# A change to a kernel

A Trainium2 kernel in raw Bass. Each change is traced through the code before it is run; then its result is given, and at the end why.

## The inputs

From the reference program:

~~~python
kernel_name = 'mk_seq_postln_d2_jaxref_r8_61a16f'
~~~

The reference program's inputs, by name, type and shape:

~~~text
L0_attn_hidden_states: float32 [4, 1024, 128]
L0_attn_Wq: float32 [128, 128]
L0_attn_Wk: float32 [128, 128]
L0_attn_Wv: float32 [128, 128]
L0_attn_conv_q: float32 [128, 4]
L0_attn_conv_k: float32 [128, 4]
L0_attn_conv_v: float32 [128, 4]
L0_attn_Wb: float32 [4, 128]
L0_attn_Wmix: float32 [4, 128]
L0_attn_norm_w: float32 [32]
L0_attn_Wo: float32 [128, 128]
L0_ffn_router_w: float32 [8, 128]
L0_ffn_w1: float32 [8, 256, 128]
L0_ffn_w2: float32 [8, 128, 256]
L1_attn_a_param: float32 [128]
L1_attn_w_in: float32 [8, 16, 16]
L1_attn_w_a: float32 [8, 16, 16]
L1_ffn_w1_w: float32 [512, 128]
L1_ffn_w1_s: float32 [512]
L1_ffn_w2_w: float32 [512, 128]
L1_ffn_w2_s: float32 [512]
L1_ffn_h1_w: float32 [512, 512]
L1_ffn_h1_s: float32 [512]
L1_ffn_h2_w: float32 [512, 512]
L1_ffn_h2_s: float32 [512]
L1_ffn_w3_w: float32 [128, 512]
L1_ffn_w3_s: float32 [128]
~~~

## The kernel

This version passes the check below. Parts that the changes do not touch are left out, as marked.

~~~python
from contextlib import ExitStack
import numpy as np
import concourse.bass as bass
import concourse.mybir as mybir
from concourse.alu_op_type import AluOpType as ALU
F32 = mybir.dt.float32
F32R = mybir.dt.float32r
U32 = mybir.dt.uint32
ACT = mybir.ActivationFunctionType
AX = mybir.AxisListType
B, L, D = 4, 1024, 128
NH, DK, C = 4, 32, 32
TOK = 128
NT = L // TOK
W = B * TOK
CN = TOK // C
CT = B * CN
NC = NT * CT
TAPS = 4
HALO = TAPS - 1
E, HID = 8, 256
HC = HID // 128
FF = 512
FC = FF // 128
LN_EPS, RMS_EPS, L2_EPS = 1e-5, 1e-5, 1e-6
WF = 2 * FF + 2 * FC * FF + FC * 128
WM = 2 * E * HID
PIECE = 512
NPIECE = (WM + WF) // PIECE
PIECES = ((0, 1), (2, 3), (4, 5), (6, 7, 8), (9, 10, 11), (12,), (13, 14, 15), (16, 17, 18))
PIECE_BUF = tuple(p % 2 for p in range(NPIECE))
LEAD = 5
SK, SQ, SV, SATT, SKT, SVT = range(6)
NPACK = 6
C_ID, C_MEAN, C_HEAD, C_CAUSAL, C_EYE, C_SEL = 0, 128, 256, 384, 416, 448
N_CONST = C_SEL + E
V_S1, V_S2, V_HS1, V_HS2, V_S3, V_NORM, V_AP = 0, 4, 8, 12, 16, 17, 18
V_EPS, V_L2E, N_VEC = 19, 20, 21
def build(nc, io):
    ctx = ExitStack()
    with ctx:
        top = [(nc.sbuf_base + 63) // 64 * 64]
        def cols(shape):
            n = 4
            for d in shape[1:]:
                n *= d
            return (n + 31) // 32 * 32
        def over(name, shape, dt, at):
            return nc.alloc_sbuf_tensor_at(name, shape, dt, offset=at)
        def sb(name, shape, dt=F32):
            at = top[0]
            top[0] += cols(shape)
            return over(name, shape, dt, at)
        def ps(name):
            return ctx.enter_context(nc.psum_tensor(name, [128, 512], F32))
        def sem(name):
            return ctx.enter_context(nc.semaphore(name))
        cst = sb("cst", [128, N_CONST])
        vec = sb("vec", [128, N_VEC])
        ident = cst[:, C_ID:C_ID + 128]
        mean_w = cst[:, C_MEAN:C_MEAN + 128]
        head_w = cst[:, C_HEAD:C_HEAD + 128]
        causal = cst[:, C_CAUSAL:C_CAUSAL + 32]
        eye = cst[:, C_EYE:C_EYE + 32]
        centre_w = sb("centre_w", [128, 128])
        sel = sb("sel", [128, E], F32R)
        s3row = sb("s3row", [128, 128]); wsum = sb("wsum", [128, 24])
        wsm = sb("wsm", [128, 5, 128])
        wr = sb("wr", [128, E])
        beta_tok = sb("beta_tok", [128, NC])
        lg = sb("lg", [128, B, E]); mx = sb("mx", [128, B, 8]); mi = sb("mi", [128, B, 8], U32)
        mf = sb("mf", [128, B, 2]); gw = sb("gw", [128, B, 2]); gt2 = sb("gt2", [128, B, 2, E])
        gate = sb("gate", [128, B, E]); iota = sb("iota", [128, E])
# ... lines 74 to 97 left out
        texp = sb("texp", [128, 2, B, NH, C])
        spread = sb("spread", [128, 8, NH, C])
        sexp = sb("sexp", [128, B, NH, DK])
# ... lines 101 to 116 left out
        i1 = at_wfl
        kkp = over("kkp", [128, 2 * CT, C], F32, at_fa)
        apm02 = over("apm", [128, C, C], F32, at_fa + 4096)
        apms = [apm02, over("apm1", [128, C, C], F32, at_wfl - 4 * WF + 8192), apm02, over("apm3", [128, C, C], F32, at_xth)]
        tpms = [over("tpm", [128, C, C], F32, at_fa + 8192), over("tpm3", [128, C, C], F32, at_xs)]
        ttps = [over("ttp", [128, 2 * CT, C], F32, at_fa + 12288), over("ttp3", [128, 2 * CT, C], F32, at_xth)]
        ws.append(over("ws1", [128, PIECE], F32, temps + 6144))
        bank = [ps(f"bank{i}") for i in range(8)]
        xsh = [xth, over("xth1", [128, B, TOK + HALO], F32R, temps)]
        xsl = [xtl, over("xtl1", [128, B, TOK + HALO], F32R, temps + 2112)]
        pk1, pk2 = (over(n, [128, CT, NPACK, C], F32, at) for n, at in (("pk1", i1), ("pk2", at_fb)))
        pks = [pk, pk1, pk2, pk1] + [pk2] * 4
        kq = [[a1[:, :], a2[:, :]], [over(n, [128, W], F32, at_fb + 12288 + 2048 * i)[:, :] for i, n in enumerate(("k1", "q1"))]]
        squ = [[a3[:, :], a4[:, :]], [hf[:, 0, :], hf[:, 1, :]]]
        btanh = [a5[:, :], yg[:, 0, :]]
        btran = [oT[:, :], yg[:, 1, :]]
        kspread = [[spread[:, :, :, :], texp[:, :, :, :, :].rearrange("p s b h c -> p (s b) h c")],
                   [gb[:, :, :].rearrange("p s (g h c) -> p (s g) h c", h=NH, c=C),
                    over("spread1", [128, 8, NH, C], F32, at_fb + 12288)[:, :, :, :]]]
        O_G, O_U, O_H1, O_H2, O_W3 = 0, FF, 2 * FF, 2 * FF + FC * FF, 2 * FF + 2 * FC * FF
        O_UP, O_DN = 0, E * HID
        NM = WM // PIECE
        def up_or_down(p):
            return (O_DN + p * PIECE) % WM
        def dense_part(p):
            return O_W3 if p == NM else 3072 + (p - NM - 1) * PIECE if p < NM + 5 else (p - NM - 5) * PIECE
        def buf_of(p):
            return ws[PIECE_BUF[p]]
        def loaded(p):
            return S[f"ws_in{PIECE_BUF[p]}"], 16 * (PIECE_BUF[:p].count(PIECE_BUF[p]) + 1)
        CENTRED = tuple(range((WM - O_DN) // PIECE)) + (NM,)
        def part_of(p, moe, ff):
            o = up_or_down(p) if p < NM else dense_part(p)
            return (moe if p < NM else ff)[:, o:o + PIECE]
        def high_of(p):
            return part_of(p, wmh, wfh)
        def low_of(p):
            return part_of(p, wml, wfl)
# ... lines 155 to 161 stand in the diff
            mixl_done mix_act mix_o o_ready osq_done oss_done ors_done og_done wo_done x1_hi
            r_done lg_ready tk1 tk2 tk3 tk4 tk5 th_done tk6 tk7 gate_ready gtp_done gt_hi gt_ready
            gbp_done gb_ready up_done gelu_done hi1 lo0 lo1 dn_done yg_ready acc_ready
            lru_proj lru_t lru_a lru_m lru_l lru_mult lru_gx lru_b lru_scan hst_ready x3_hi x3_ready
            g_done u_done g_act glu_f glu_hi fa_ready h1_done h1_act h1_hi fb_ready h2_done h2_act h2_hi f2_ready
            w3_done out_stored""".split()
        S = {n: sem(n) for n in names}
        for n in "1234":
            for k in ("d", "sq", "var", "rs", "x"):
                S[k + n] = sem(f"ln{n}_{k}")
        S["y3"], S["mu3"] = sem("ln3_y"), sem("ln3_mu")
        START = """m2_done wu_ready qp_step os_done s_ready o_copied x1 d2
            dn_done lo0 lo1 gelu_done yg_ready acc_ready gb_ready w3_done gt_ready rs3 d3 lg_ready mix_act
            hst_ready out_stored fa_ready h1_done h2_done fb_ready x4 o_ready rs4 d4 x3_ready
            g_act glu_f""".split()
        CREDIT = {n: 1 for n in START}
        def after(name, n):
            return S[name], n + CREDIT.get(name, 0)
        block = ctx.enter_context(nc.Block())
        V, A, P, G = nc.vector, nc.scalar, nc.tensor, nc.gpsimd
        def rep(ap, axis, n):
            shape = list(ap.shape)
            shape[axis] = n
            return ap.broadcast_to(shape)
        def heads(n):
            return rep(cst[:, C_HEAD:C_HEAD + 128].rearrange("p (o h c) -> p o h c", o=1, h=NH), 1, n)
        def f32(ap):
            return ap.bitcast(F32)
        def by_seq(ap):
            return ap.rearrange("p (b n) -> p b n", b=B)
        LN_EXP, LN, SILU = "natural_log_exp_and_others", "natural_log", "silu_and_others"
        def by_chunk(ap):
            return ap.rearrange("p (c i) -> p c i", c=CT)
        def need(eng, name, n):
            if n > 0:
                eng.wait_ge(S[name], n)
        def slot(t):
            return 1 if t % 2 == 0 or t >= LEAD else 0
# ... lines 200 to 238 left out
        def _(sp):
# ... lines 240 to 253 left out
            def load_xs(t):
                need(sp, "beta_proj", t)
# ... lines 256 to 262 left out
            def store_pack(t):
                c0 = 0
                need(sp, "kt_done", t + 1)
                need(sp, "vt_done", t + 1)
                if t > LEAD:
# ... lines 268 to 270 left out
                    sp.dma_start(io["pack"][:, t * CT:t * CT + c0, :, :], pks[t][:, 0:c0, 1:, :])\
# ... lines 272 to 274 left out
                sp.dma_start(io["pack"][:, t * CT + c0:(t + 1) * CT, :, :], pks[t][:, c0:, 1:, :])\
# ... lines 276 to 323 left out
            def dense(m, a, f, inv=0):
                if isinstance(m, int) and m == 0:
# ... lines 326 to 331 left out
            def tails(f, m, a, l, inv=0):
                if a is not None and (not isinstance(a, int) or a < NT - 1):
                    if isinstance(a, int) and a == 3:
# ... lines 335 to 341 left out
        def _(pe):
# ... lines 343 to 345 left out
                mm(out, wh, xl, start=start, stop=False)
                mm(out, wl, xh, start=False, stop=False)
                return mm(out, wh, xh, start=False, stop=stop)
            def flat(ap):
                return ap.rearrange("p h c -> p (h c)")
            def beta(t):
                pe.wait_ge(S["xs_in"], 16 * t + 16)
                if t < LEAD:
                    need(pe, "bt_ready", t)
                elif t != LEAD + 1:
                    need(pe, "gram_read", 2 * t)
                    if t == NT - 1:
                        pe.wait_ge(*after("gb_ready", E))
                mm(by_seq(bank[beta_bank(t)][:, :]), wsm[:, 0, :], xs[:, :, HALO:HALO + TOK]).then_inc(S["beta_proj"], 1)
            def project(t, m):
                pe.wait_ge(S["xt_ready"], t + 1)
                if t < LEAD:
                    need(pe, "qkv_act", 3 * (t - 1) + m + 1)
                elif m < 2:
                    need(pe, "rs_ln", 2 * (t - 1) + m + 1)
                    if t == NT - 1:
                        pe.wait_ge(*after("gelu_done", 3 * E))
                elif t != LEAD + 1:
                    need(pe, "gram_read", 2 * (t - 1) + 1)
                    if t == NT - 1:
                        pe.wait_ge(*after("yg_ready", E))
                o = project_bank(t, m)
                xh, xl = xsh[x_slot(t)], xsl[x_slot(t)]
                for k in range(TAPS):
                    i = mm3(by_seq(bank[o][:, :]), wtaph[:, m, k, :], wtapl[:, m, k, :],
                            xh[:, :, k:k + TOK], xl[:, :, k:k + TOK], start=k == 0, stop=k == TAPS - 1)
                i.then_inc(S["qkv_proj"], 1)
            def squares(t):
                for m in range(2):
                    pe.wait_ge(S["sq_done"], 2 * t + m + 1)
                    if t > 1:
                        need(pe, "rs_ln", 2 * (t - 1) + m + 1)
# ... lines 383 to 389 stand in the diff
                if t >= LEAD and t != LEAD + 1:
                    pe.wait_ge(*((S["bt_ready"], t + 1) if g else (S["qkv_act"], 3 * t + 3)))
                for c in range(8):
                    i = mm(bank[6 + g][:, c * 64:(c + 1) * 64], flat(kspread[slot(t)][g][:, c, :, :]),
                           flat(pks[t][:, g * 8 + c, SK:SQ + 1, :]))
                i.then_inc(S["gram_done"], 1)
            pe.wait_ge(S["w_in"], 32)
            pe.wait_ge(S["wtap_done"], 1)
            beta(0)
            for m in range(3):
                project(0, m)
            pe.wait_ge(S["cst_in"], 16)
            mm(bank[6][:, 0:D], vec[:, V_S3:V_S3 + 1].broadcast_to([128, 128]), ident).then_inc(S["s3_row"], 1)
            pe.wait_ge(S["s3_read"], 1)
            squares(0)
            beta(1)
            project(1, 0)
            project(1, 1)
            squares(1)
            project(1, 2)
            beta(2)
            project(2, 0)
            gram(0, 0)
            gram(0, 1)
            project(2, 1)
            gram(1, 0)
            gram(1, 1)
            project(2, 2)
            for t in range(2, LEAD):
                squares(t)
                if t + 1 < LEAD:
                    beta(t + 1)
                    for m in range(3):
                        project(t + 1, m)
                gram(t, 0)
                gram(t, 1)
            pe.wait_ge(S["s_zero"], 1)
            pe.wait_ge(S["fw_in"], 32)
            pe.wait_ge(S["qkv_act"], 3 * LEAD)
# ... lines 429 to 568 left out
            def dense(m, a, f, inv=0):
                if a is not None:
                    pe.wait_ge(*after("lg_ready", a))
                    if isinstance(m, int) and m == 0:
                        pe.wait_ge(S["qkv_act"], 3 * (LEAD + 2))
                        pe.wait_ge(S["bt_ready"], LEAD + 2)
                    delta_wu(a, 0)
                if isinstance(m, int) and m in (0, 1):
                    pe.wait_ge(S["ws_lo"], WM // PIECE)
                    pe.wait_ge(S["rs_ln"], 2 * (LEAD + 2 + m))
                for e in range(E):
                    if m is not None:
                        up(m, e)
                        if isinstance(m, int) and m in (0, 1) and e == 0:
# ... lines 583 to 627 left out
            def tails(f, m, a, l, inv=0):
                if f is not None:
                    last = f + 2 if m is not None else NT
                    if isinstance(f, int) and f == 0:
# ... lines 632 to 686 left out
        def _(act):
# ... lines 688 to 691 left out
            def heads_in(t, m):
                s, p = slot(t), last_in(slot, t)
                act.wait_ge(S["qkv_proj"], 3 * t + m + 1)
# ... lines 695 to 698 left out
                if m < 2:
                    need(act, "kq_done", 2 * p + 2)
                    need(act, "gram_done", 2 * p + 2)
                    A.activation(kq[s][m], bk[:, :], ACT.Silu).then_inc(S["qkv_act"], 1)
                    act.wait_ge(S["qkv_act"], 3 * t + m + 1)
                    A.activation(squ[s][m], kq[s][m], ACT.Square).then_inc(S["sq_done"], 1)
                else:
                    need(act, "pk_stored", 16 * last_in(pack_slot, t))
                    A.activation(pks[t][:, :, SV, :], by_chunk(bk[:, :]), ACT.Silu).then_inc(S["qkv_act"], 1)
            def beta_in(t):
                act.wait_ge(S["beta_proj"], t + 1)
                need(act, "beta_tmp", last_in(slot, t) + 1)
                if t == NT - 1:
                    act.wait_ge(*after("d2", 1))
                A.activation(btanh[slot(t)], bank[beta_bank(t)][:, :], ACT.Tanh, scale=0.5).then_inc(S["bt_ready"], 1)
            def norms_ln(t):
                s = slot(t)
                for m in range(2):
                    act.wait_ge(S["ss_done"], 2 * t + m + 1)
                    A.activation(squ[s][m], bank[squares_bank(t) + m][:, :], ACT.Ln, bias=l2e).then_inc(S["rs_ln"], 1)
            def norms_exp(t):
                s = slot(t)
                for m in range(2):
                    act.wait_ge(S["rs_ln"], 2 * t + m + 1)
                    A.activation(squ[s][m], squ[s][m], ACT.Exp, scale=-0.5).then_inc(S["rs_act"], 1)
            def key_spread(t, g):
                s, p = slot(t), last_in(slot, t)
                act.wait_ge(S["kq_done"], 2 * t + 1 + g)
                need(act, "gram_done", 2 * p + g + 1)
                for h in range(NH):
                    i = A.activation(kspread[s][g][:, :, h, :], pks[t][:, g * 8:(g + 1) * 8, SK, :], ACT.Copy,
                                     scale=head_w[:, h * DK:h * DK + 1])
                i.then_inc(S["kexp_done"], 1)
            act.wait_ge(S["w_in"], 32)
            for m in range(3):
                heads_in(0, m)
            beta_in(0)
            heads_in(1, 0)
            heads_in(1, 1)
            beta_in(1)
            A.preload_act_table_set(LN_EXP)
            norms_ln(0)
            norms_ln(1)
            norms_exp(0)
            norms_exp(1)
# ... lines 744 to 752 stand in the diff
                    heads_in(t, m)
                beta_in(t)
                A.preload_act_table_set(LN_EXP)
                norms_ln(t)
                norms_exp(t)
                key_spread(t, 0)
                key_spread(t, 1)
            def square(n, t, src, dst):
                act.wait_ge(*after("d" + n, t + 1))
                A.activation(dst[:, :], src[:, :], ACT.Square).then_inc(S["sq" + n], 1)
            def rstd_ln(n, t, bk, dst):
                act.wait_ge(S["var" + n], t + 1)
                A.activation(dst[:, :], bank[bk][:, :], ACT.Ln, bias=eps).then_inc(S["rs" + n], 1)
            def rstd_exp(n, t, dst):
                act.wait_ge(*after("rs" + n, 2 * t + 1) if n in "34" else (S["rs" + n], 2 * t + 1))
                A.activation(dst[:, :], dst[:, :], ACT.Exp, scale=-0.5).then_inc(S["rs" + n], 1)
            def mix_tanh(a):
                act.wait_ge(S["mixl_done"], a + 1)
                act.wait_ge(*after("x1", a))
                A.activation(a4[:, :], bank[3][:, :], ACT.Tanh, scale=0.5).then_inc(S["mix_act"], 1)
            def head_squares(a):
                act.wait_ge(*after("o_ready", a + 1))
                A.activation(a2[:, :], a1[:, :], ACT.Square).then_inc(S["osq_done"], 1)
            def head_ln(a):
                act.wait_ge(S["oss_done"], a + 1)
                A.activation(a5[:, :], bank[2][:, :], ACT.Ln, scale=1.0 / DK, bias=eps).then_inc(S["ors_done"], 1)
            def head_exp(a):
                act.wait_ge(S["ors_done"], 2 * a + 1)
                A.activation(a5[:, :], a5[:, :], ACT.Exp, scale=-0.5).then_inc(S["ors_done"], 1)
            def attention_square(a):
                act.wait_ge(S["wo_done"], a + 1)
                A.activation(a2[:, :], bank[3][:, :], ACT.Square).then_inc(S["sq1"], 1)
            def lru_tanh(m):
                act.wait_ge(S["x2"], m + 1)
                act.wait_ge(S["lru_proj"], 2 * m + 1)
                A.activation(m1[:, :], bank[0][:, :], ACT.Tanh, scale=0.5).then_inc(S["lru_t"], 1)
                act.wait_ge(S["lru_proj"], 2 * m + 2)
                A.activation(m2[:, :], bank[1][:, :], ACT.Tanh, scale=0.5).then_inc(S["lru_t"], 1)
            def lru_decay(m):
                act.wait_ge(S["lru_t"], 2 * m + 2)
                A.activation(m4[:, :], m2[:, :], ACT.Exp, scale=spv[:, 11:12], bias=spv[:, 11:12])\
                    .then_inc(S["lru_a"], 1)
                A.activation(m3[:, :], m2[:, :], ACT.Exp, scale=spv[:, 10:11], bias=spv[:, 10:11])\
                    .then_inc(S["lru_a"], 1)
            def lru_root(m):
                act.wait_ge(S["lru_m"], m + 1)
                A.activation(m4[:, :], m4[:, :], ACT.Ln, scale=-1.0).then_inc(S["lru_l"], 1)
                act.wait_ge(S["lru_l"], m + 1)
                A.activation(m4[:, :], m4[:, :], ACT.Exp, scale=0.5).then_inc(S["lru_mult"], 1)
            def gate_tanh(a):
                act.wait_ge(S["tk3"], a + 1)
                A.activation(gw[:, :, 0], gw[:, :, 1], ACT.Tanh, scale=0.5).then_inc(S["th_done"], 1)
            def ramp1(a, s):
                for c in range(3):
                    heads_in(s, c)
                beta_in(s)
                A.preload_act_table_set(LN_EXP)
                norms_ln(s)
                norms_exp(s)
                key_spread(s, 0)
                key_spread(s, 1)
                mix_tanh(a)
                heads_in(s + 1, 0)
                beta_in(s + 1)
            def ramp2(a, s):
                head_squares(a)
                heads_in(s, 1)
                A.preload_act_table_set(LN_EXP)
                head_ln(a)
                head_exp(a)
                norms_ln(s)
                norms_exp(s)
                attention_square(a)
                key_spread(s, 0)
                rstd_ln("1", a, 2, a4)
                rstd_exp("1", a, a4)
                A.preload_act_table_set(SILU)
                heads_in(s, 2)
                key_spread(s, 1)
                gate_tanh(a)
            def ramp3(m, a, s):
# ... lines 834 to 851 left out
                key_spread(s, 0)
                key_spread(s, 1)
# ... lines 854 to 860 left out
            def dense(m, a, f, inv=0):
                for e in range(E):
                    if m is not None:
# ... lines 864 to 871 left out
                        if e == 0 and isinstance(m, int) and m in (0, 1):
                            act.wait_ge(S["gram_done"], 2 * (LEAD + 2 + m))
                        if e == 1 and isinstance(m, int) and m in (0, 1):
# ... lines 875 to 961 left out
                if A_:
                    gate_tanh(a)
                if M_:
                    A.preload_act_table_set(LN_EXP)
                    rstd_ln("3", m, 1, m3)
                    rstd_exp("3", m, m3)
                if F_:
                    gelu2(f, 2)
                    gelu2(f, 3)
            schedule(act, (ramp1, ramp2, ramp3), dense, tails)
        @block.gpsimd
        def _(pool):
            for name, n in CREDIT.items():
                pool.sem_inc(S[name], n)
            pool.wait_ge(S["cst_in"], 16)
            def solve(p, rows):
                apm, tpm = apms[p], tpms[p // 3]
                for j in rows:
                    n, k, done = C - 1 - j, j + 1, (C - 1) * p + j
                    if j == 0:
                        pool.wait_ge(S["inv_in"], p + 1)
                        pool.wait_ge(S["tinit"], 2 * p + 2)
                    need(pool, "t_step", done)
                    m = tmp[:, 0:n * k].rearrange("p (i k) -> p i k", i=n)
                    a = rep(apm[:, j, j + 1:C].rearrange("p (i o) -> p i o", o=1), 2, k)
                    r = rep(tpm[:, j:j + 1, 0:k], 1, n)
                    G.tensor_tensor(m, a, r, ALU.mult).then_inc(S["t_mul"], 1)
                    pool.wait_ge(S["t_mul"], done + 1)
                    o = tpm[:, j + 1:C, 0:k]
                    G.tensor_tensor(o, o, m, ALU.subtract).then_inc(S["t_step"], 1)
            def solve_init(p):
                tpm = tpms[p // 3]
                if p == 3:
                    pool.wait_ge(S["ws_lo"], NPIECE)
                    pool.wait_ge(S["qkv_proj"], 3 * NT)
                else:
                    need(pool, "t_turned", p)
                G.memset(tpm[:, :, :], 0.0).then_inc(S["tinit"], 1)
# ... lines 1000 to 1005 stand in the diff
                    pool.wait_ge(S["gram_done"], 2 * LEAD - 2)
                    pool.wait_ge(S["t_ready"], 1)
                    src = ttps[0][:, 0:CT, :].rearrange("p (b n) c -> p b n c", b=B)
                else:
                    pool.wait_ge(S["tb_in"], 16 * a)
                    src = tb
                pool.wait_ge(*after("m2_done", CN * a + max(n - 1, 0)))
                G.tensor_tensor(texp[:, n % 2, :, :, :], rep(src[:, :, n:n + 1, :], 2, NH), heads(B), ALU.mult)\
                    .then_inc(S["texp_ready"], 1)
            def ramp1(a, s):
                t_spread(a, 0)
                t_spread(a, 1)
                solve_init(1)
                solve(1, range(5))
                t_spread(a, 2)
                solve(1, range(5, 11))
                t_spread(a, 3)
                solve(1, range(11, C - 1))
            def ramp2(a, s):
                t_spread(a + 1, 0)
                t_spread(a + 1, 1)
                solve_init(2)
                solve(2, range(10))
            def ramp3(m, a, s):
                t_spread(a + 1, 0)
                t_spread(a + 1, 1)
                solve(2, range(17, C - 1))
            def dense(m, a, f, inv=0):
                for e in range(E):
                    if m is not None:
                        k = E * m + e
                        pool.wait_ge(S["hi1"], k + 1)
                        sh, sl = high_slot(e) + 1, low_slot(e) + 1
                        G.tensor_tensor(fbl[:, sl, :], hf[:, 1, :], f32(fbh[:, sh, :]), ALU.subtract)\
                            .then_inc(S["lo1"], 1)
                        if e:
                            pool.wait_ge(*after("yg_ready", k))
                            if e == 1:
# ... lines 1044 to 1046 left out
                            G.tensor_tensor(acc[:, :], (x1 if e == 1 else acc)[:, :], yg[:, (e - 1) % 2, :], ALU.add)\
# ... lines 1048 to 1052 left out
                    if isinstance(m, int) and m == 0 and e < E - 1:
# ... lines 1054 to 1060 left out
            def tails(f, m, a, l, inv=0):
                if f is not None:
                    for c in range(FC):
                        pool.wait_ge(S["glu_hi"], FC * f + c + 1)
                        G.tensor_tensor(fal[:, c, :], hf[:, c % 2, :], f32(fah[:, c, :]), ALU.subtract)\
                            .then_inc(S["fa_ready"], 1)
                    for o in range(FC):
                        pool.wait_ge(S["h1_hi"], FC * f + o + 1)
                        G.tensor_tensor(fbl[:, o, :], hf[:, o % 2, :], f32(fbh[:, o, :]), ALU.subtract)\
                            .then_inc(S["fb_ready"], 1)
                if a is not None and (not isinstance(a, int) or a < NT - 1):
                    t_spread(a + 1, 0)
                    t_spread(a + 1, 1)
                if f is not None:
                    for o in range(FC):
                        pool.wait_ge(S["h2_hi"], FC * f + o + 1)
                        G.tensor_tensor(fal[:, o, :], hf[:, o % 2, :], f32(fah[:, o, :]), ALU.subtract)\
# ... lines 1078 to 1084 left out
        def _(dve):
            tt, ts, stt = V.tensor_tensor, V.tensor_scalar, V.scalar_tensor_tensor
            dve.wait_ge(S["conv_in"], 32)
            tt(wtap[:, :, :, :], rep(wqkv[:, :, :].rearrange("p m (o n) -> p m o n", o=1), 2, TAPS),
               conv[:, :, :, :], ALU.mult).then_inc(S["wtap_f"], 1)
            dve.wait_ge(S["wtap_hi"], 1)
            tt(wtapl[:, :, :, :], wtap[:, :, :, :], f32(wtaph[:, :, :, :]), ALU.subtract).then_inc(S["wtap_done"], 1)
            def split_x(t):
                x = x_slot(t)
                dve.wait_ge(S["xs_in"], 16 * t + 16)
                need(dve, "qkv_proj", 3 * last_in(x_slot, t) + 3)
# ... lines 1096 to 1098 left out
            def unit_rows(t):
                s = slot(t)
                pack = pks[t]
                need(dve, "pk_stored", 16 * last_in(pack_slot, t))
                for m in range(2):
                    dve.wait_ge(S["rs_act"], 2 * t + m + 1)
                    tt(pack[:, :, SK + m, :], by_chunk(kq[s][m]), by_chunk(squ[s][m]), ALU.mult).then_inc(S["kq_done"], 1)
                dve.wait_ge(S["kq_done"], 2 * t + 1)
                V.transpose(pack[:, :, SKT, :], pack[:, :, SK, :]).then_inc(S["kt_done"], 1)
            def value_rows(t):
                pack = pks[t]
                dve.wait_ge(S["qkv_act"], 3 * t + 3)
                V.transpose(pack[:, :, SVT, :], pack[:, :, SV, :]).then_inc(S["vt_done"], 1)
            def beta_rows(t):
                s = slot(t)
# ... lines 1114 to 1116 left out
                ts(beta_tok[:, t * CT:(t + 1) * CT], btran[s][:, 0:W:C], 0.5, 0.5, ALU.mult, ALU.add)\
                    .then_inc(S["beta_tok_done"], 1)
            def gram_rows(t, g):
                pack = pks[t]
                bk = bank[6 + g][:, :].rearrange("p (c s i) -> p c s i", c=8, s=2)
                dve.wait_ge(S["gram_done"], 2 * t + g + 1)
# ... lines 1123 to 1125 left out
                tt(pack[:, g * 8:(g + 1) * 8, SATT, :], bk[:, :, 1, :],
                   rep(causal.rearrange("p (o i) -> p o i", o=1), 1, 8), ALU.mult)
                tt(kkp[:, c0:c0 + 8, :], bk[:, :, 0, :],
                   rep(beta_tok[:, t * CT + g * 8:t * CT + g * 8 + 8].rearrange("p (c o) -> p c o", o=1), 2, C),
                   ALU.mult).then_inc(S["gram_read"], 1)
# ... lines 1131 to 1135 left out
            def solve_out(p):
# ... lines 1137 to 1143 left out
                tt(ttp[:, :, :], ttp[:, :, :],
                   rep(beta_tok[:, 2 * p * CT:2 * (p + 1) * CT].rearrange("p (c o) -> p c o", o=1), 2, C), ALU.mult)\
                    .then_inc(S["t_ready"], 1)
            def centre_rows(w, total, name, count):
                V.tensor_reduce(total, w, AX.X, ALU.add).then_inc(S[name + "_sum"], 1)
                dve.wait_ge(S[name + "_sum"], count)
                ts(total, total, -1.0 / D, None, ALU.mult).then_inc(S[name + "_mean"], 1)
                dve.wait_ge(S[name + "_mean"], count)
                tt(w, w, rep(total.rearrange("p (g o) -> p g o", o=1), 2, D), ALU.add).then_inc(S[name + "_cen"], 1)
            def split_pieces(pieces):
                for p in pieces:
                    dve.wait_ge(*loaded(p))
                    if p in CENTRED:
                        w = buf_of(p)[:, :].rearrange("p (g o) -> p g o", o=D)
                        if p == NM:
                            tt(w, w, rep(s3row[:, :].rearrange("p (g o) -> p g o", g=1), 1, FC), ALU.mult)\
# ... lines 1160 to 1169 left out
            def sp_op(i):
                i.then_inc(S["sp_step"], 1)
                n_sp[0] += 1
                dve.wait_ge(S["sp_step"], n_sp[0])
            col = lambda k: spv[:, k:k + 1]
            def softplus_log():
                n_sp[0] = 2
                dve.wait_ge(S["sp_step"], 2)
                sp_op(ts(col(2), col(1), 2.0, None, ALU.add))
                sp_op(V.reciprocal(col(3), col(2)))
                sp_op(tt(col(4), col(1), col(3), ALU.mult))
                sp_op(tt(col(5), col(4), col(4), ALU.mult))
                sp_op(ts(col(6), col(5), 1.0 / 17, 1.0 / 15, ALU.mult, ALU.add))
                for k in (13, 11, 9, 7, 5, 3, 1):
                    sp_op(tt(col(7), col(6), col(5), ALU.mult))
                    sp_op(ts(col(6), col(7), 1.0 / k, None, ALU.add))
                sp_op(tt(col(7), col(6), col(4), ALU.mult))
                sp_op(ts(col(8), ap, 0.0, None, ALU.max))
                sp_op(stt(col(9), col(7), 2.0, col(8), ALU.mult, ALU.add))
                sp_op(ts(col(10), col(9), -4.0, None, ALU.mult))
                sp_op(ts(col(11), col(9), -8.0, None, ALU.mult))
            split_x(0)
            dve.wait_ge(S["w_in"], 32)
            stt(col(0), ap, -1.0, ap, ALU.mult, ALU.max).then_inc(S["sp_step"], 1)
            dve.wait_ge(S["cst_in"], 16)
            V.tensor_copy(sel[:, :], cst[:, C_SEL:C_SEL + E])
            tt(centre_w[:, :], ident, mean_w, ALU.subtract).then_inc(S["cen_ready"], 1)
            V.memset(f32(gtT[:, :]), 0.0)
            V.memset(sexp[:, :, :, :], 0.0)
            V.memset(hst[:, :], 0.0).then_inc(S["s_zero"], 1)
            dve.wait_ge(S["s3_row"], 1)
            V.tensor_copy(s3row[:, :], bank[6][:, 0:D]).then_inc(S["s3_read"], 1)
            split_x(1)
            centre_rows(wsm[:, 2:3, :], wsum[:, 20:21], "wo", 1)
            beta_rows(0)
            value_rows(0)
            split_x(2)
            split_pieces(PIECES[0][:1])
            beta_rows(1)
            unit_rows(0)
            unit_rows(1)
            split_pieces(PIECES[0][1:2])
            gram_rows(0, 0)
            gram_rows(0, 1)
            gram_rows(1, 0)
            gram_rows(1, 1)
            solve_in(0)
            value_rows(1)
            split_x(3)
            split_pieces(PIECES[1][:2])
            for t in range(2, LEAD):
                unit_rows(t)
                if t == LEAD - 1:
                    split_pieces(PIECES[t - 1][2:])
                    solve_in(1)
                value_rows(t)
                if t + 2 <= LEAD:
                    split_x(t + 2)
                beta_rows(t)
                split_pieces(PIECES[t][:2])
                gram_rows(t, 0)
                gram_rows(t, 1)
# ... lines 1232 to 1238 stand in the diff
            def scale(n, t, buf, rs, out):
                dve.wait_ge(*after("rs" + n, 2 * t + 2) if n in "34" else (S["rs" + n], 2 * t + 2))
                return tt(out[:, :], buf[:, :], rs[:, :], ALU.mult)
            def delta_spread(t, n):
                k = CN * t + n
                dve.wait_ge(*after("m2_done", k + 1))
                dve.wait_ge(*after("os_done", k))
                tt(spread[:, :, :, :], rep(bank[0][:, 0:256].rearrange("p (s o c) -> p s o c", s=8, o=1), 2, NH),
                   heads(8), ALU.mult).then_inc(S["wu_ready"], 1)
            def delta_qp(t, n):
                k = CN * t + n
                dve.wait_ge(S["m4_done"], k + 1)
                bk = bank[1][:, 0:256].rearrange("p (b s c) -> p b s c", b=B, s=2)
                tt(qpc[:, :, 0, :], pk[:, n:CT:CN, SQ, :], bk[:, :, 0, :], ALU.subtract).then_inc(S["qp_step"], 1)
                tt(qpc[:, :, 1, :], rep(eye.rearrange("p (o c) -> p o c", o=1), 1, B), bk[:, :, 1, :],
                   ALU.subtract).then_inc(S["qp_step"], 1)
            def delta_out(t, n):
                k = CN * t + n
                dve.wait_ge(*after("os_done", k + 1))
                ob = bank[2][:, 0:256].rearrange("p (b s c) -> p b s c", b=B, s=2)
                for h in range(NH):
                    i = V.transpose(sexp[32 * h:32 * h + 32, :, h, :], ob[32 * h:32 * h + 32, :, 1, :])
                i.then_inc(S["s_ready"], 1)
                V.tensor_copy(oT[:, :].rearrange("p (b n c) -> p b n c", b=B, n=CN)[:, :, n, :], ob[:, :, 0, :])\
                    .then_inc(S["o_copied"], 1)
            def gated(m, e):
                k = E * m + e
                dve.wait_ge(*after("dn_done", k + 1))
                dve.wait_ge(*after("gb_ready", k + 1))
                dve.wait_ge(*after("acc_ready", (E - 1) * m + max(e - 1, 0)))
                tt(yg[:, e % 2, :], bank[6][:, :], gb[:, e % 2, :], ALU.mult).then_inc(S["yg_ready"], 1)
            def mix(a):
                vT = pk[:, :, SV, :]
                dve.wait_ge(*after("o_copied", CN * a + CN))
                tt(by_chunk(a3[:, :]), by_chunk(oT[:, :]), vT, ALU.subtract).then_inc(S["mix_o"], 1)
                dve.wait_ge(*after("mix_act", a + 1))
                dve.wait_ge(S["mix_o"], 2 * a + 1)
                stt(a3[:, :], a4[:, :], 1.0, a3[:, :], ALU.add, ALU.mult).then_inc(S["mix_o"], 1)
            def mix_end(a):
                dve.wait_ge(S["mix_o"], 2 * a + 2)
                stt(by_chunk(a1[:, :]), by_chunk(a3[:, :]), 0.5, pk[:, :, SV, :], ALU.mult, ALU.add)\
                    .then_inc(S["o_ready"], 1)
            def head_scale(a):
                dve.wait_ge(S["ors_done"], 2 * a + 2)
                stt(a3[:, :], a1[:, :], vec[:, V_NORM:V_NORM + 1], a5[:, :], ALU.mult, ALU.mult)\
                    .then_inc(S["og_done"], 1)
            def lru_input(m):
                dve.wait_ge(S["lru_t"], 2 * m + 1)
                stt(m1[:, :], m1[:, :], 1.0, x2[:, :], ALU.add, ALU.mult).then_inc(S["lru_gx"], 1)
                dve.wait_ge(S["lru_a"], 2 * m + 1)
                ts(m4[:, :], m4[:, :], 1.0, -1e-19, ALU.subtract, ALU.min).then_inc(S["lru_m"], 1)
            def lru_scan(m):
                dve.wait_ge(S["lru_mult"], m + 1)
                dve.wait_ge(S["lru_gx"], m + 1)
                stt(m1[:, :], m1[:, :], 0.5, m4[:, :], ALU.mult, ALU.mult).then_inc(S["lru_b"], 1)
                dve.wait_ge(S["lru_b"], m + 1)
                dve.wait_ge(*after("hst_ready", m))
                for b in range(B):
                    c = slice(b * TOK, (b + 1) * TOK)
                    i = V.tensor_tensor_scan(m2[:, c], m3[:, c], m1[:, c], hst[:, b:b + 1], ALU.mult, ALU.add)
# ... lines 1299 to 1309 left out
            def top_two(a):
# ... lines 1311 to 1326 left out
                for s in range(2):
                    i = tt(gt2[:, :, s, :], rep(iota[:, :].rearrange("p (o e) -> p o e", o=1), 1, B),
                           rep(mf[:, :, s:s + 1], 2, E), ALU.is_equal)
                i.then_inc(S["tk5"], 1)
            def gate_weights(a):
                dve.wait_ge(S["th_done"], a + 1)
                ts(gw[:, :, 1], gw[:, :, 0], -0.5, 0.5, ALU.mult, ALU.add).then_inc(S["tk6"], 1)
                dve.wait_ge(S["tk6"], 2 * a + 1)
                ts(gw[:, :, 0], gw[:, :, 0], 0.5, 0.5, ALU.mult, ALU.add).then_inc(S["tk6"], 1)
                dve.wait_ge(S["tk6"], 2 * a + 2)
                dve.wait_ge(S["tk5"], a + 1)
                for s in range(2):
                    i = tt(gt2[:, :, s, :], gt2[:, :, s, :], rep(gw[:, :, s:s + 1], 2, E), ALU.mult)
# ... lines 1340 to 1347 left out
            def ramp1(a, s):
                delta_spread(a, 0)
                split_pieces(PIECES[s])
                delta_qp(a, 0)
                delta_out(a, 0)
                delta_spread(a, 1)
                delta_qp(a, 1)
                split_x(s + 1)
                delta_out(a, 1)
                delta_spread(a, 2)
                delta_qp(a, 2)
                unit_rows(s)
                delta_out(a, 2)
                delta_spread(a, 3)
                value_rows(s)
                beta_rows(s)
                delta_qp(a, 3)
                gram_rows(s, 0)
                delta_out(a, 3)
                mix(a)
                mix_end(a)
                gram_rows(s, 1)
            def ramp2(a, s):
                solve_in(2)
                split_pieces(PIECES[s][:2])
                head_scale(a)
                unit_rows(s)
                beta_rows(s)
                solve_out(1)
                attention_norm(a)
                top_two(a)
                value_rows(s)
                gram_rows(s, 0)
                gate_weights(a)
                gram_rows(s, 1)
                gate_rows(a)
                split_pieces(PIECES[s][2:])
                split_x(s + 1)
# ... lines 1386 to 1391 stand in the diff
                unit_rows(s)
                top_two(a)
                centre("3", m, m1, 0)
                gate_weights(a)
                value_rows(s)
                beta_rows(s)
                gram_rows(s, 0)
                gate_rows(a)
                gram_rows(s, 1)
            def dense(m, a, f, inv=0):
                if a is not None:
                    delta_spread(a, 0)
                for e in range(E):
                    if isinstance(m, int) and m == 0 and e in (2, 4, 6):
                        split_pieces(PIECES[NT - 1][e // 2 - 1:e // 2])
                    if inv == 1 and e == 2:
                        solve_out(2)
                        solve_in(3)
                    if m is not None:
                        k = E * m + e
                        sh, sl = high_slot(e), low_slot(e)
                        dve.wait_ge(*after("gelu_done", 3 * k + 2))
                        dve.wait_ge(*after("dn_done", E * m + max(e - 1, 0)))
                        if e == 0 and isinstance(m, int) and m in (0, 1):
                            dve.wait_ge(S["pk_half"], 16 * (m + 1))
                        tt(fbl[:, sl, :], hf[:, 0, :], f32(fbh[:, sh, :]), ALU.subtract).then_inc(S["lo0"], 1)
                        dve.wait_ge(*after("gelu_done", 3 * k + 3))
                        V.tensor_copy(fbh[:, sh + 1, :], hf[:, 1, :]).then_inc(S["hi1"], 1)
                    if m is not None and e == E - 1:
                        gated(m, e - 1)
                    if a is not None:
                        (delta_out if e % 2 else delta_qp)(a, e // 2)
                    if e == 0 and f is not None:
                        dve.wait_ge(*after("w3_done", f + 1))
                        dve.wait_ge(*after("out_stored", 16 * f))
                        tt(f1[:, :], bank[6][:, :], x3[:, :], ALU.add).then_inc(S["d4"], 1)
                    if e == 0:
                        x = m - 1 if m is not None else f + 1 if f is not None else NT
                        if not isinstance(x, int) or 0 <= x < NT:
# ... lines 1431 to 1453 left out
            def tails(f, m, a, l, inv=0):
                F_, M_, A_, L_ = f is not None, m is not None, a is not None, l is not None
                def glu(c):
# ... lines 1457 to 1459 left out
                    if c == 0 and isinstance(f, int) and f == 0:
# ... lines 1461 to 1464 left out
                    stt(hf[:, c % 2, :], bank[5 + 2 * (c % 2)][:, :], vec[:, V_S2 + c:V_S2 + c + 1],
                        gb[:, c % 2, :], ALU.mult, ALU.mult).then_inc(S["glu_f"], 1)
# ... lines 1467 to 1511 left out
def _layout(a):
    f = lambda n: np.asarray(a[n], dtype=np.float32)
    T = lambda m: np.ascontiguousarray(m.T)
# ... lines 1515 to 1520 left out
    rep = lambda m: np.repeat(m, DK, axis=0).T
# ... lines 1522 to 1527 left out
    wsm = np.stack([rep(f("L0_attn_Wb")), rep(f("L0_attn_Wmix")), f("L0_attn_Wo").T,
# ... lines 1529 to 1545 left out
    vec[:, V_NORM] = np.tile(f("L0_attn_norm_w"), NH)
# ... lines 1547 to 1572 left out
~~~

## The check

Each version is built for the chip and then run in the instruction-level simulator with its race detector on. The run must end, and the outputs must be finite and agree with the reference within bounds. A version can fail by a data race, a semaphore race, a deadlock, NaN or inf, wrong values, a read of memory that it has not written, or a refusal by the build. The simulator fills memory that was never written with NaN and refuses most reads of bytes that still belong to an earlier tile.

## Change 1, to the kernel above

~~~diff
--- before.py
+++ after.py
@@ -155,7 +155,7 @@
         names = """w_in cst_in conv_in x_in pk_half pk_stored pk_loaded tb_in fw_in ws_in0 ws_in1 ws_hi ws_lo xs_in tt_stored
             ws_sum ws_mean ws_cen s3_row s3_read cen_ready w3_scaled wo_sum wo_mean wo_cen
             wtap_f wtap_hi wtap_done xt_hi xt_ready
-            beta_proj qkv_proj qkv_act sq_done ss_done rs_ln rs_act kq_done kt_done vt_done kexp_done gram_done
+            beta_proj qkv_proj qkv_act sq_done ss_done rs_ln rs_act kq_done kt_done vt_done kexp_done kexp_pool gram_done
             bt_ready beta_tmp beta_tok_done gram_read
             inv_in tinit t_mul t_step t_turned t_ready s_zero sp_step
             texp_ready m2_done wu_ready m4_done qp_step os_done s_ready o_copied
@@ -383,7 +383,10 @@
                     mm(bank[squares_bank(t) + m][:, :], head_w, squ[slot(t)][m]).then_inc(S["ss_done"], 1)
             def gram(t, g):
                 pe.wait_ge(S["kq_done"], 2 * t + 2)
-                pe.wait_ge(S["kexp_done"], 2 * t + g + 1)
+                if t < 2:
+                    pe.wait_ge(S["kexp_pool" if g else "kexp_done"], t + 1)
+                else:
+                    pe.wait_ge(S["kexp_done"], 2 * t + g - 1)
                 need(pe, "gram_read", 2 * (t - 1) + g + 1)
                 if t == 0:
                     pe.wait_ge(S["rs_ln"], 4)
@@ -744,9 +747,7 @@
             act.wait_ge(S["sp_step"], 1)
             A.activation(spv[:, 1:2], spv[:, 0:1], ACT.Exp, scale=-1.0).then_inc(S["sp_step"], 1)
             key_spread(0, 0)
-            key_spread(0, 1)
             key_spread(1, 0)
-            key_spread(1, 1)
             heads_in(1, 2)
             for t in range(2, LEAD):
                 for m in range(3):
@@ -1000,6 +1001,10 @@
                 pool.wait_ge(S["tinit"], 2 * p + 1)
                 G.memset(tpm[:, :, :].rearrange("p i k -> p (i k)")[:, 0:C * C:C + 1], 1.0).then_inc(S["tinit"], 1)
             solve_init(0)
+            for t in range(2):
+                pool.wait_ge(S["kq_done"], 2 * t + 1)
+                G.tensor_tensor(kspread[slot(t)][1], rep(pks[t][:, 8:16, SK:SK + 1, :], 2, NH), heads(8), ALU.mult)\
+                    .then_inc(S["kexp_pool"], 1)
             solve(0, range(C - 1))
             def t_spread(a, n):
                 if isinstance(a, int) and a == 0:
@@ -1232,7 +1237,6 @@
                 if t < LEAD - 2 or t == LEAD - 1:
                     split_pieces(PIECES[t][2:])
             solve_out(0)
-            softplus_log()
             def centre(n, t, buf, bk):
                 dve.wait_ge(S["mu" + n], t + 1)
                 tt(buf[:, :], buf[:, :], bank[bk][:, :], ALU.subtract).then_inc(S["d" + n], 1)
@@ -1386,6 +1390,7 @@
             def ramp3(m, a, s):
                 head_scale(a)
                 scale("2", m, m1, m3, x2).then_inc(S["x2"], 1)
+                softplus_log()
                 lru_input(m)
                 attention_norm(a)
                 lru_scan(m)
~~~

### Trace

1. The diff, hunk by hunk.
 - Names: a new semaphore `kexp_pool`, with no entry in `START`, so it starts at 0.
 - PE `gram`: the wait becomes `kexp_pool` or `kexp_done` at t + 1 for t < 2, and `kexp_done` at 2t + g - 1 afterwards.
 - ACT: `key_spread(0, 1)` and `key_spread(1, 1)` are removed, so two `kexp_done` increments and their waits on `kq_done` go with them.
 - Pool: after `solve_init(0)`, two multiplies write `kspread[slot(t)][1]` for t = 0, 1 behind `kq_done` at 2t + 1, each incrementing `kexp_pool`.
 - DVE setup: `softplus_log()` leaves the place after `solve_out(0)`.
 - DVE `ramp3`: `softplus_log()` is placed after the `x2` increment and before `lru_input(m)`. It touches `spv` and `sp_step`.

2. Semaphore name. `S = {n: sem(n) for n in names}` creates `kexp_pool`. Only the Pool loop increments it and only PE waits on it, at 1 and 2. The Trainium skill gives 256 semaphores per NeuronCore, of which some are reserved; the change adds one name to the printed ones.

3. Counts in `gram`. ACT now issues `key_spread(0, 0)` giving 1, `key_spread(1, 0)` giving 2, then for t = 2 values 3 and 4, for t = 4 values 7 and 8. PE waits: t = 0, g = 0 at 1; t = 1, g = 0 at 2; t = 2 at 3 and 4; t = 4 at 7 and 8; t = 7 at 13 and 14. For t = 7 ACT has issued 2 + 2*5 = 12 before t = 7 (t = 2..6), so its spreads give 13 and 14. The counts agree, and for g = 1 at t < 2 the Pool gives 1 and 2, as waited.

4. Operands of the Pool multiply. `pks[t][:, 8:16, SK:SK + 1, :]` is [128, 8, 1, 32], and `rep(..., 2, NH)` makes it [128, 8, 4, 32]. `heads(8)` has the same shape, and so does `kspread[..][1]` in both slots. All are SBUF fp32, and dim 0 holds the partitions, so GpSimd may use them. `heads` reads `cst`, and Pool has passed `pool.wait_ge(S["cst_in"], 16)`. The key rows are written by the m = 0 multiply of `unit_rows`, whose increment is value 2t + 1 of `kq_done`; the source read is covered.

5. Which bytes does the Pool multiply write? `slot(0)` is 1 because 0 % 2 == 0, and `slot(1)` is 0. For t = 0 the target is `kspread[1][1]`, which is `over("spread1", [128, 8, NH, C], F32, at_fb + 12288)`: 8*4*32*4 = 4096 bytes, from at_fb + 12288 to at_fb + 16384. For t = 1 the target is `kspread[0][1]`, the view of `texp`.

6. What else lives at at_fb + 12288? `kq` has, for slot 1, `over(n, [128, W], F32, at_fb + 12288 + 2048 * i)` for `k1`, `q1`. W = 512, so each is 2048 bytes: `k1` fills 12288..14336 and `q1` fills 14336..16384. `spread1` therefore covers exactly `k1` and `q1`.

7. Is q1 read by the time the Pool writes? `unit_rows(0)` runs, for m = 0 then m = 1, `tt(pack[:, :, SK + m, :], by_chunk(kq[s][m]), by_chunk(squ[s][m]), ALU.mult).then_inc(S["kq_done"], 1)` with s = 1. `kq_done` at 1 means that k1 has been read; the read of q1 completes at 2. The removed `key_spread(0, 1)` waited `S["kq_done"], 2 * t + 1 + g`, which is 2 for g = 1. The Pool waits `2 * t + 1`, which is 1. So the m = 1 read of `kq[1][1]` on DVE can be pending or running while GpSimd overwrites chunks 4 to 7 of `spread1`, which are the bytes of q1.

8. Could another wait order them? Before that multiply the Pool passes `cst_in`, then in `solve_init(0)` `need(pool, "t_turned", 0)`, which is dropped because n is 0, then `tinit` values of its own. None of these follows the second `kq_done` increment. On the other side the m = 1 multiply waits only on `rs_act` at 2, which ACT produces without regard to the Pool. The engines are independent processors that meet only at semaphores, as the Trainium skill's architecture page states. Nothing orders the Pool write against the DVE read: a data race on q1. If the write lands first, the query rows of tile 0 are also wrong.

9. The t = 1 multiply: it waits `kq_done` at 3 and writes `texp`, while `kq[0]` is `a1`, `a2`. The printed lines show no overlap between them; where `a1` and `a2` lie is left out. The later reuse of both targets goes through PE: `gram(t, 1)` waits `kexp_pool`, and `heads_in(2, 0)` and `key_spread(2, 1)` wait on `gram_done` at 2. That part is ordered.

10. Does the Pool placement deadlock? `unit_rows(0)` and `unit_rows(1)` on DVE come before any `gram_rows`, and need `rs_act` up to 4 from ACT, which does not wait on Pool. `solve(0, ...)` waits `inv_in`, which follows the grams, and the grams need `kexp_pool` first, issued earlier in Pool order. No cycle shows.

11. The moved `softplus_log()`. It writes `col(10)` and `col(11)`, read by ACT in `lru_decay`: `scale=spv[:, 11:12], bias=spv[:, 11:12]`. That function waits only `S["lru_t"], 2 * m + 2`, and `lru_tanh` waits `x2` at m + 1 and `lru_proj`. Formerly the columns were written on DVE before `x2`, each step closed by a wait on `sp_step`, so `x2` carried the order.

12. Now `scale("2", ...)...then_inc(S["x2"], 1)` precedes `softplus_log()`. After x2 the DVE has more than twenty dependent small steps to do, while ACT can go on to `lru_decay` with no wait on `sp_step` shown. The call in `ramp3` on ACT lies in left-out lines, so a wait there cannot be excluded, but the body of `lru_decay` shows none. On the printed lines this is a second unordered pair on `spv`, and if ACT is early it reads columns never written.

13. Ranking. The q1 overlap is met first, in the setup for tile 0, and holds on every schedule because no path of semaphores orders the two accesses. The `spv` race comes much later, in `ramp3`; its NaN or unwritten read would only follow after the earlier report. The forecast is a data race between the Pool's write to `spread1` and DVE's read of `q1`.

Verdict before the run: it fails with a data race (chance of passing: 3 in 100).

### Result

The version failed with a data race.

~~~text
RaceCondition: Single-core race (core 0)
WRITE(spread1_133) without proper synchronization with prior op READ(q1_132) which is DVE instruction #30, but this WRITE is only synchronized with DVE instructions through #29.
Prior Instruction I-6484 : DVE TensorTensor wait:S[rs_act]>=2 out=[dt.float32@pk_93_set+32:[[3072, 128], [192, 16], [1, 32]]] in=[dt.float32@q1_132_set:[[512, 128], [1, 512]], dt.float32@hf_79_set+512:[[1024, 128], [1, 512]]] op=AluOpType.mult  update:S[kq_done]++1
Current Instruction I-5401 :  PL TensorTensor wait:S[kq_done]>=1 out=[dt.float32@spread1_133_set:[[1024, 128], [1, 1024]]] in=[dt.float32@pk_93_set+1536:[[3072, 128], [192, 8], [0, 4], [1, 32]], dt.float32@cst_49_set+256:[[456, 128], [0, 8], [1, 128]]] op=AluOpType.mult  update:S[kexp_pool]++1
Prior Instruction Traceback:
  File
~~~

## Trying a fix

Step 7 found it: DVE #30 is the m = 1 multiply reading `q1`; the Pool write to `spread1` waits `kq_done` at 1, covering #29 only. It must wait for 2t + 2. Step 12 names the second missing order: `x2` must follow `softplus_log()`.

~~~diff
--- before.py
+++ after.py
@@ -1003,5 +1003,5 @@
             solve_init(0)
             for t in range(2):
-                pool.wait_ge(S["kq_done"], 2 * t + 1)
+                pool.wait_ge(S["kq_done"], 2 * t + 2)
                 G.tensor_tensor(kspread[slot(t)][1], rep(pks[t][:, 8:16, SK:SK + 1, :], 2, NH), heads(8), ALU.mult)\
                     .then_inc(S["kexp_pool"], 1)
@@ -1390,6 +1390,6 @@
             def ramp3(m, a, s):
                 head_scale(a)
+                softplus_log()
                 scale("2", m, m1, m3, x2).then_inc(S["x2"], 1)
-                softplus_log()
                 lru_input(m)
                 attention_norm(a)
~~~

At `kq_done` 2 the read of `q1` is complete, and at 4 both tile 1 reads are. DVE reaches 4 without Pool, so no cycle arises. The last `sp_step` wait now precedes the `x2` increment, which `lru_tanh` awaits before `lru_decay` reads `spv`. What remains is an overlap or a `kexp_done` wait in left-out lines, or a second `ramp3` call; each looks unlikely. Chance of passing: 88 in 100.

The patched version passed the check.

The run confirms both patched orders together, though no run tested either hunk alone and the patched version was not run on a chip. It cures the fault.

"It must wait for 2t + 2" is shown only for t = 0: at t = 1 the write goes to `texp`, so 4 may be more order than needed. "`x2` must follow `softplus_log()`" is too strong: an `sp_step` wait in `lru_decay` would keep the overlap given up here. How often `ramp3` runs, which the forecast for the patch left open, rests on left-out lines.

## Why change 1 failed

The rule: a write over aliased bytes must be ordered, by its own wait or by another path, after the last read of all the bytes it covers. It comes from the code's addresses and counts, and from the Trainium skill's architecture page, by which engines meet only through semaphores. Before the change, the `+ g` in the wait of `key_spread` supplied that order.

A chip can be harmed (not run): Pool may overwrite the query rows before DVE reads them. The shared SBUF port is a lock that whoever starts first takes, so it sets no order.

The trace in hindsight. The forecast was right, by the true cause; steps 6 and 7 decided it. Recounted against the code, these hold: the `kexp_done` values of step 3, 12 issued before t = 7, and chunks 4 to 7 as the bytes of `q1`.

One detail is false: step 9 puts the reuse of both targets behind `gram_done` at 2. `slot(2)` is 1, so `heads_in(2, 0)` and `key_spread(2, 1)` reuse only the bytes of `spread1`. `texp` belongs to slot 0, which tile 3 uses next, and `key_spread(3, 1)` waits for `gram_done` at 4, taking `last_in(slot, 3)` as 1. The reuse is still ordered, so the verdict does not change.

Step 12's second fault rested partly on left-out lines. The patched version removes that doubt by running the 24 `sp_op` calls before the `x2` increment, but no run shows the fault alone. It keeps the Pool placement and passed, which settles step 10's deadlock doubt. It also raises the wait of the t = 1 multiply from 3 to 4, so it does not settle step 9's doubt about `texp` under the wait of 3.

To carry over. When work moves to another engine with a rewritten wait, compare the new count with the removed one, and check which aliased buffers the output covers and which count ends their last read.
